# A change to a kernel

A Trainium2 kernel in raw Bass. Each change is traced through the code before it is run; then its result is given, and at the end why.

## The inputs

From the reference program:

~~~python
kernel_name = 'mk_cond_seq_d1_seqx_r2_45b632'
~~~

The reference program's inputs, by name, type and shape:

~~~text
x: float32 [2, 2048, 512]
cond_1024: float32 [2, 512]
L0_cond_Wqkv: float32 [512, 1536]
L0_cond_Wproj: float32 [512, 512]
L0_cond_bproj: float32 [512]
L0_cond_W1: float32 [512, 2048]
L0_cond_b1: float32 [2048]
L0_cond_W2: float32 [2048, 512]
L0_cond_b2: float32 [512]
L0_cond_g1: float32 [512]
L0_cond_be1: float32 [512]
L0_cond_g2: float32 [512]
L0_cond_be2: float32 [512]
L0_cond_Wada: float32 [512, 3072]
L0_cond_bada: float32 [3072]
~~~

## The kernel

This version passes the check below. Parts that the changes do not touch are left out, as marked.

~~~python
from contextlib import ExitStack
import concourse.bass as bass
from concourse import mybir
F32 = mybir.dt.float32
F32R = mybir.dt.float32r
BF16 = mybir.dt.bfloat16
ACT = mybir.ActivationFunctionType
ALU = mybir.AluOpType
AX = mybir.AxisListType
P = 128
BATCH, SEQ, D = 2, 2048, 512
HEADS, HD = 16, 32
HID = 4 * D
TOK = BATCH * SEQ
KT = D // P
HT = HID // P
CH = 512
NCH = TOK // CH
TT = CH // P
GH = P // HD
NG = BATCH * HEADS // GH
KEYT = SEQ // P
QC = SEQ // CH
SCALE = float(HD) ** -0.5
EPS = 1e-5
NEG = -1e30
LOWEST = -3e38
# ... lines 28 to 30 left out
def raw(ap):
    return ap.bitcast(F32)
def terms(a_hi, a_lo, b_hi, b_lo):
    return ((a_hi, b_hi), (a_lo, b_hi), (a_hi, b_lo))
def await_count(eng, carrier, sem, value):
    eng.wait_ge(sem, value)
    eng.sem_inc(carrier, 1)
class Common:
    def __init__(self, nc, ctx):
        def sb(name, shape, dt=F32):
            return ctx.enter_context(nc.sbuf_tensor(name, shape, dt))
        def dram(name, shape):
            return nc.dram_tensor(name, shape, F32, kind="Internal").ap()
        self.ident = sb("ident", [P, P])
# ... lines 45 to 47 left out
        self.ones = sb("ones", [P, P])
        self.vcol = sb("vcol", [P, V_ROWS])
        self.cond_t = sb("cond_t", [P, KT, BATCH])
        self.mod = sb("mod", [P, BATCH, 24])
        self.aff1 = sb("aff1", [P, BATCH, 2, KT])
        self.aff2 = sb("aff2", [P, BATCH, 2, KT])
# ... lines 54 to 60 stand in the diff
def wave(eng, body, pairs, last_differs=True):
    with eng.Fori(0, pairs - 1) as i:
        for u in range(2):
            body(2 * i + u, u, True)
    for u in range(2):
        body(2 * (pairs - 1) + u, u, u == 0)
def newton_rstd(nc, dve, link, ve, sd, r, t):
    link(nc.vector.reciprocal(r, sd))
    link(nc.vector.tensor_tensor(t, r, r, ALU.mult))
    link(nc.vector.tensor_tensor(t, t, ve, ALU.mult))
    link(nc.vector.tensor_scalar(t, t, -0.5, 1.5, ALU.mult, ALU.add))
    link(nc.vector.tensor_tensor(r, r, t, ALU.mult))
def phase_qkv(nc, K, x, cond, wada, bada, vecs, wqkv):
    with ExitStack() as ctx:
        def sb(name, shape, dt=F32):
            return ctx.enter_context(nc.sbuf_tensor(name, shape, dt))
        def pb(name, shape):
            return ctx.enter_context(nc.psum_tensor(name, shape, F32))
        def sem(name):
            return ctx.enter_context(nc.semaphore(name))
# ... lines 81 to 128 left out
        qk_stored = [sem(f"a_{n}_stored") for n in "qk"]
        v_stored = sem("a_v_stored")
        chain = sem("a_dve_chain")
        held = sem("a_wait_carrier")
        block = ctx.enter_context(nc.Block())
        @block.sync
        def _(sp):
            sp.dma_start(cnd[:, 0, :], cond).then_inc(v_loaded, 16)
            for at, v in vecs:
                n = v.shape[0] // P
                sp.dma_start(vrow[at:at + n, :], v.rearrange("(t p) -> t p", p=P)).then_inc(v_loaded, 16)
# ... lines 140 to 142 left out
            with nc.sync.Fori(0, NCH // 2) as i:
                for u in range(2):
                    n = 2 * i + u
                    await_count(sp, held, x_free, n + 1)
                    sp.dma_start(xs[:, u, :, :],
                                 x[bass.ds(n * CH, CH), :].rearrange("(t p) d -> p t d", p=P)).then_inc(x_loaded[u], 16)
        @block.gpsimd
        def _(pool):
            nc.gpsimd.memset(K.ident[:, :], 0.0).then_inc(c_ready, 1)
# ... lines 152 to 154 left out
            nc.gpsimd.memset(K.ones[:, :], 1.0).then_inc(c_ready, 1)
# ... lines 156 to 163 left out
        def _(act):
            act.wait_ge(v_loaded, 16 * (1 + len(vecs)))
            nc.scalar.activation(cnd[:, 1, :], cnd[:, 0, :], ACT.Exp, scale=-1.0).then_inc(silu_e, 1)
            act.wait_ge(w_loaded, 16 * KT)
            for t in range(KT):
                nc.scalar.activation(w_hi[:, t, :], w_raw[:, t, :], ACT.Copy).then_inc(w_hi_ready, 1)
# ... lines 170 to 172 left out
            def body(n, u, more):
                if more:
                    std(n + 1)
                for j in range(2 * KT):
                    act.wait_ge(acc_ready, NT * n + j + 1 + 1)
                    nc.scalar.activation(st_hi[:, j // KT, j % KT, :], acc[j % 4][:, :], ACT.Copy).then_inc(hi_ready, 1)
# ... lines 179 to 184 left out
                for half in range(2):
                    act.wait_ge(qk_stored[half], 32 * (n + 1))
                act.wait_ge(v_stored, 16 * (n + 1))
            def store_qk(n, half):
                act.wait_ge(acc_free, NT * n + KT * (half + 1) + 4)
                for part, st in enumerate((st_hi, st_lo)):
                    act.dma_start(K.qk[half, part, :, bass.ds(n * CH, CH)].rearrange("(t p) n -> p t n", p=P),
                                  raw(st[:, half, :, :])).then_inc(qk_stored[half], 16)
# ... lines 193 to 195 left out
        def _(dve):
# ... lines 197 to 204 left out
            nc.vector.tensor_tensor(cnd[:, 2, :], cnd[:, 1, :], cnd[:, 0, :], ALU.mult).then_inc(silu_r, 1)
# ... lines 206 to 218 left out
            for t in range(KT):
                dve.wait_ge(w_hi_ready, t + 1)
                nc.vector.tensor_tensor(w_lo[:, t, :], w_raw[:, t, :], raw(w_hi[:, t, :]), ALU.subtract).then_inc(w_split, 1)
            dve.sem_inc(x_free, 2)
            dve.sem_inc(tp_free, 2)
            dve.sem_inc(acc_free, 4)
            base = links[0]
            CHAINS = 7
            def norm(n, u):
                at = [0]
                def lk(ins):
                    at[0] += 1
                    ins.then_inc(chain, 1)
                    dve.wait_ge(chain, n * CHAINS + base + at[0])
# ... lines 233 to 236 left out
                dve.sem_inc(held, 1)
# ... lines 238 to 240 left out
                nc.vector.tensor_scalar(ve[:, :], mv[:, :, 1], EPS, None, ALU.add).then_inc(var_ready, 1)
# ... lines 242 to 244 left out
                for t in range(TT):
                    nc.vector.tensor_scalar(xn[:, t, :], xs[:, u, t, :], mv[:, t, 0:1], rstd[:, t:t + 1],
                                            ALU.subtract, ALU.mult).then_inc(xn_ready, 1)
                dve.wait_ge(xn_ready, TT * (n + 1))
                dve.sem_inc(x_free, 1)
            def modulate(n, u, t):
                b = n // (NCH // BATCH)
                dve.wait_ge(tp_ready, n * KT + t + 1 + 1)
                nc.vector.tensor_scalar(y32[:, t % 2, :], tp[t % 2][:, :], aff(b, 0, t), aff(b, 1, t),
                                        ALU.mult, ALU.add).then_inc(tp_free, 1)
# ... lines 255 to 257 left out
                nc.vector.tensor_tensor(xm_lo[:, u, t, :], y32[:, t % 2, :], raw(xm_hi[:, u, t, :]),
                                        ALU.subtract).then_inc(xm_ready, 1)
            def aff(b, which, t):
                if isinstance(b, int):
                    return K.aff1[:, b, which, t:t + 1]
                return K.aff1[:, bass.ds(b, 1), which, t:t + 1]
            def body(n, u, more):
                if more:
                    norm(n + 1, 1 - u)
                    dve.wait_ge(acc_ready, NT * n + 1)
                for j in range(NT):
                    if more and 0 <= j - AHEAD < KT:
                        modulate(n + 1, 1 - u, j - AHEAD)
                    if j < 2 * KT:
                        dve.wait_ge(hi_ready, 2 * KT * n + j + 1)
                        nc.vector.tensor_tensor(st_lo[:, j // KT, j % KT, :], acc[j % 4][:, :],
                                                raw(st_hi[:, j // KT, j % KT, :]), ALU.subtract).then_inc(acc_free, 1)
# ... lines 275 to 279 left out
                dve.sem_inc(v_ready, 1)
# ... lines 281 to 285 left out
        def _(pe):
            pe.wait_ge(c_ready, 9)
            pe.wait_ge(v_loaded, 16 * (1 + len(vecs)))
            nc.tensor.transpose(misc[:, 0:V_ROWS], vrow[:, :], K.ident[0:V_ROWS, 0:V_ROWS]).then_inc(small_pe, 1)
            pe.wait_ge(silu_r, 1)
            pe.wait_ge(small_dve, 1)
            for t in range(KT):
                ins = nc.tensor.transpose(misc[:, 64 + t * BATCH:64 + (t + 1) * BATCH], cnd[:, 2, t * P:(t + 1) * P],
                                          K.ident[0:BATCH, 0:BATCH])
# ... lines 295 to 302 left out
            pe.sem_inc(tp_ready, 1)
            pe.sem_inc(acc_ready, 1)
            def turn(n, t):
                pe.wait_ge(tp_free, n * KT + t + 1)
                if t == 0:
                    pe.wait_ge(xn_ready, TT * (n + 1))
                for s in range(TT):
                    ins = nc.tensor.transpose(tp[t % 2][:, s * P:(s + 1) * P], xn[:, s, t * P:(t + 1) * P], K.ident[:, :])
                ins.then_inc(tp_ready, 1)
            def body(n, u, more):
                pe.wait_ge(xm_ready, 2 * KT * (n + 1))
                for j in range(NT):
                    if more and 0 <= j - AHEAD < KT:
                        turn(n + 1, j - AHEAD)
                    pe.wait_ge(acc_free, NT * n + j + 1)
                    for t in range(KT):
                        if j < 2 * KT:
                            cols = slice(j * P, (j + 1) * P)
                            ops = terms(w_hi[:, t, cols], w_lo[:, t, cols], xm_hi[:, u, t, :], xm_lo[:, u, t, :])
                        else:
                            cols = slice((j - 2 * KT) * P, (j - 2 * KT + 1) * P)
                            ops = terms(xm_hi[:, u, t, cols], xm_lo[:, u, t, cols], w_hi[:, t, 2 * D:], w_lo[:, t, 2 * D:])
                        for k, (a, b) in enumerate(ops):
                            ins = nc.tensor.matmul(acc[j % 4][:, :], a, b, start=(t == 0 and k == 0),
                                                   stop=(t == KT - 1 and k == 2))
                    ins.then_inc(acc_ready, 1)
            for t in range(KT):
                turn(0, t)
            pe.wait_ge(w_split, KT)
# ... lines 332 to 375 stand in the diff
        def pb(name, shape):
            return ctx.enter_context(nc.psum_tensor(name, shape, F32))
        def sem(name):
# ... lines 379 to 401 stand in the diff
        m_ready = sem("b_m_ready")
        m_stored = sem("b_m_stored")
        mx_ready = sem("b_mx_ready")
        mx_free = sem("b_mx_free")
        mcol_ready = sem("b_mcol_ready")
        st_ready = sem("b_st_ready")
        exp_done = sem("b_exp_done")
        pv_done = sem("b_pv_done")
# ... lines 410 to 417 stand in the diff
        block = ctx.enter_context(nc.Block())
        def st_count(g, pairs):
            return 2 * L.NS * g + pairs + 1
        def exp_count(g, pairs):
            return 2 * L.NS * g + pairs + 2
        def pv_count(g, steps):
# ... lines 424 to 431 stand in the diff
                    body(2 * i + u, u, True)
            body(NG - 2, 0, True)
            body(NG - 1, 1, False)
        @block.sync
# ... lines 436 to 520 stand in the diff
            per_group(nc.sync, body)
        @block.gpsimd
        def _(pool):
# ... lines 524 to 622 stand in the diff
            pe.sem_inc(st_ready, 1)
# ... lines 624 to 708 stand in the diff
        def sb(name, shape, dt=F32):
            return ctx.enter_context(nc.sbuf_tensor(name, shape, dt))
        def pb(name, shape):
            return ctx.enter_context(nc.psum_tensor(name, shape, F32))
        def sem(name):
            return ctx.enter_context(nc.semaphore(name))
# ... lines 715 to 756 left out
        o_free = sem("p_o_free")
# ... lines 758 to 772 left out
        held = sem("c_wait_carrier")
        block = ctx.enter_context(nc.Block())
        @block.sync
        def _(sp):
            sp.dma_start(bias[:, :], bproj.rearrange("(a n) -> a n", a=1)).then_inc(w_loaded, 16)
            sp.dma_start(w_raw[:, :, :], wproj.rearrange("(t p) n -> p t n", p=P)).then_inc(w_loaded, 16)
            with nc.sync.Fori(0, NCH // 2) as i:
                for u in range(2):
                    n = 2 * i + u
                    b = n // (NCH // BATCH)
                    await_count(sp, held, o_free, n + 1)
                    sp.dma_start(o_in[:, u, :, :],
                                 K.o[bass.ds(b * KT, KT), :, bass.ds((n % (NCH // BATCH)) * CH, CH)].rearrange("g p n -> p g n")).then_inc(o_loaded[u], 16)
                    await_count(sp, held, x_free, n + 1)
                    sp.dma_start(xs[:, u, :, :],
                                 x[bass.ds(n * CH, CH), :].rearrange("(t p) d -> p t d", p=P)).then_inc(x_loaded[u], 16)
        @block.gpsimd
        def _(pool):
            pool.dma_start(ada[:, :, :], wada[:, M0 * P:M1 * P].rearrange("(t p) n -> p t n", p=P)).then_inc(ada_loaded, 16)
            def body(n, u):
                for t in range(KT):
# ... lines 794 to 796 left out
                    nc.gpsimd.tensor_tensor(o_lo[:, t, :], o_in[:, u, t, :], raw(o_hi[:, t, :]), ALU.subtract).then_inc(lo_ready, 1)
                pool.wait_ge(lo_ready, KT * (n + 1))
                pool.sem_inc(o_free, 1)
            pool.sem_inc(o_free, 2)
# ... lines 801 to 804 left out
        def _(act):
            act.wait_ge(w_loaded, 32)
            nc.scalar.activation(bias_hi[:, :], bias[:, :], ACT.Copy).then_inc(w_hi_ready, 1)
            nc.scalar.activation(w_hi[:, :, :], w_raw[:, :, :], ACT.Copy).then_inc(w_hi_ready, 1)
            def high(n, u):
                act.wait_ge(o_loaded[u], 16 * (n // 2) + 16)
                act.wait_ge(acc_ready, TT * n + 1)
                for t in range(KT):
                    nc.scalar.activation(o_hi[:, t, :], o_in[:, u, t, :], ACT.Copy).then_inc(hi_ready, 1)
            def body(n, u, more):
# ... lines 815 to 822 left out
                for hl, t in enumerate((xm_hi, xm_lo)):
                    act.dma_start(K.xm2[hl, :, bass.ds(n * CH, CH)].rearrange("(t p) n -> p t n", p=P),
                                  raw(t[:, :, :])).then_inc(xm_stored, 16)
                act.wait_ge(x2_stored[u], 16 * (n // 2) + 16)
                act.sem_inc(x_free, 1)
                act.wait_ge(xm_stored, 32 * (n + 1))
                act.sem_inc(xm_free, 1)
            act.sem_inc(x_free, 2)
            act.sem_inc(xm_free, 1)
# ... lines 832 to 834 left out
        def _(dve):
# ... lines 836 to 869 left out
            def body(n, u, more):
                at = [0]
# ... lines 872 to 913 left out
        def _(pe):
# ... lines 915 to 928 left out
            def project(n):
                for s in range(TT):
# ... lines 931 to 933 left out
                    cols = slice(s * P, (s + 1) * P)
# ... lines 935 to 952 left out
def phase_mlp(nc, K, w1, w2, b2, out):
    with ExitStack() as ctx:
        def sb(name, shape, dt=F32):
            return ctx.enter_context(nc.sbuf_tensor(name, shape, dt))
        def pb(name, shape):
            return ctx.enter_context(nc.psum_tensor(name, shape, F32))
        def sem(name):
            return ctx.enter_context(nc.semaphore(name))
# ... lines 961 to 996 left out
        held = sem("m_wait_carrier")
        block = ctx.enter_context(nc.Block())
        @block.sync
        def _(sp):
# ... lines 1001 to 1015 left out
        def _(pool):
            pass
        @block.scalar
        def _(act):
            act.wait_ge(b_loaded, 16)
            nc.scalar.activation(bias_hi[:, :], bias[:, :], ACT.Copy).then_inc(bias_ready, 1)
            for i in range(2 * NP):
                act.wait_ge(w_loaded, 16 * (i + 1))
                dst = (w1_hi if i % 2 == 0 else w2_hi)[:, i // 2, :, :]
# ... lines 1025 to 1035 left out
        def _(dve):
# ... lines 1037 to 1061 left out
        def _(pe):
# ... lines 1063 to 1065 left out
            def multiply(n, j):
# ... lines 1067 to 1072 left out
                for s in range(TT):
                    cols = slice(s * P, (s + 1) * P)
# ... lines 1075 to 1084 left out
            with nc.tensor.Fori(0, NCH) as n:
                pe.wait_ge(xm_loaded, 16 * (n + 1))
                for j in range(HT + LAG):
                    if j < HT:
                        pe.wait_ge(hid_free, HT * n + j + 1)
                        cols = slice((j % KT) * P, (j % KT + 1) * P)
# ... lines 1091 to 1103 left out
        K = Common(nc, ctx)
# ... lines 1105 to 1115 left out
def kernel(**inputs):
# ... lines 1117 to 1122 left out
    for name in _INS:
        a = _np.ascontiguousarray(inputs[name])
        arrays[f"in_{name}_dram"] = a
        args.append(nc.dram_tensor(f"in_{name}_dram", a.shape, _mybir.dt.from_np(a.dtype), kind="ExternalInput").ap())
    for i, (shape, dtype) in enumerate(_OUTS):
        dt = _mybir.dt.from_np(_np.dtype(dtype))
        args.append(nc.dram_tensor(f"out_{i}_dram", shape, dt, kind="ExternalOutput").ap())
# ... lines 1130 to 1132 left out
~~~

## The check

Each version is built for the chip and then run in the instruction-level simulator with its race detector on. The run must end, and the outputs must be finite and agree with the reference within bounds. A version can fail by a data race, a semaphore race, a deadlock, NaN or inf, wrong values, a read of memory that it has not written, or a refusal by the build. The simulator fills memory that was never written with NaN and refuses most reads of bytes that still belong to an earlier tile. The race detector takes semaphore waits and drains, with what follows from them, as order. Queue order serves between TensorE's matmuls and transposes, except in the row-tile case below; on another engine it does not order a compute instruction's write after an earlier compute instruction's read, whatever the distance. It also counts as data races, when nothing orders them, two engines on one PSUM bank and 32-partition quadrant, reads included; two matmuls from different row tiles of one tiling mode into one bank and quadrant; and two Pool instructions in which different Q7 cores both read or both write the same 16 partitions, the cores being counted from each operand's start partition. A wait on an engine's compute instruction covers its earlier compute instructions. Most reads of SBUF or PSUM bytes last written under another tensor's name are refused, padding included.

## Change 1, to the kernel above

~~~diff
--- before.py
+++ after.py
@@ -54,7 +54,7 @@
         self.gate = sb("gate", [P, 2, BATCH, D])
         self.qk = dram("qk_scratch", (2, 2, D, TOK))
         self.v = dram("v_scratch", (TOK, D))
-        self.m = dram("m_scratch", (NG, 2, GH * KEYT, P))
+        self.m = dram("m_scratch", (QC, 2, GH * CH))
         self.o = dram("o_scratch", (NG, P, SEQ))
         self.x2 = dram("x2_scratch", (TOK, D))
         self.xm2 = dram("xm2_scratch", (2, D, TOK))
@@ -332,44 +332,74 @@
             wave(nc.tensor, body, NCH // 2)
 class Plan:
     def __init__(self):
-        self.steps = [(c, kt) for c in range(QC) for kt in range((c + 1) * TT)]
+        self.order = list(range(QC))[::-1]
+        self.steps = [(pos, kt) for pos, c in enumerate(self.order) for kt in range((c + 1) * TT)]
         self.NS = len(self.steps)
-        self.first = [self.steps.index((c, 0)) for c in range(QC)]
-        self.last = [self.steps.index((c, (c + 1) * TT - 1)) for c in range(QC)]
-        self.jobs = [(h, qt, kc, min(CH, (qt + 1) * P - kc * CH))
-                     for h in range(GH) for qt in range(KEYT) for kc in range(qt // TT + 1)]
-        self.NJ = len(self.jobs)
-        self.JOBS = self.NJ + 2
-        self.adds, done = [], 0
+        self.last = [self.steps.index((pos, (c + 1) * TT - 1)) for pos, c in enumerate(self.order)]
+        LATER = 3
+        self.batch = [[(pos, h, t, kc, min(CH, (c * TT + t + 1) * P - kc * CH))
+                       for kc in range(c + 1)[::-1] for h in range(GH) for t in range(TT)]
+                      for pos, c in enumerate(self.order)]
+        self.opening = self.batch[0] + [0]
+        self.items = []
+        for pos in (*range(1, QC), 0):
+            start = len(self.items)
+            self.items += self.batch[pos]
+            if pos != 1:
+                self.items.insert(start + LATER, (pos or QC) - 1)
+        self.items.append(0)
+        self.NI = len(self.items)
+        DIRECT = 4
+        self.adds, self.opens, done, held = [], set(), 0, None
         self.released = []
-        for s, (c, kt) in enumerate(self.steps):
-            if c >= 1 and kt >= 2:
+        for s, (pos, kt) in enumerate(self.steps):
+            if self.direct(s, DIRECT):
+                self.released.append(done)
+                continue
+            if kt == 1:
+                self.released.append(done + 1)
+            else:
                 done += 1
                 self.adds.append(s)
-            self.released.append(done + 1 if c >= 1 and kt == 1 else done)
+                self.released.append(done)
         self.NA = done
-        weight = [CH - max(0, kt - c * TT) * P for c, kt in self.steps]
-        FROM, TO = 2, self.NS - 4
+        weight = [self.width(s) for s in range(self.NS)]
+        FROM, TO = 1, self.NS - 4
         span = sum(weight[FROM:TO])
-        cost = sum(w + 64 for *_, w in self.jobs)
-        self.jobs_at, at, spent, passed = [[] for _ in self.steps], 0, 0, 0
+        price = [P if isinstance(it, int) else it[4] + 64 for it in self.items]
+        total, spent, at, passed = sum(price), 0, 0, 0
+        self.items_at = [[] for _ in self.steps]
         for s in range(FROM, TO):
             passed += weight[s]
-            while at < self.NJ and (spent + (self.jobs[at][3] + 64) / 2) * span <= passed * cost:
-                self.jobs_at[s].append(at)
-                spent += self.jobs[at][3] + 64
+            while at < self.NI - 1 and (spent + price[at] / 2) * span <= passed * total:
+                self.items_at[s].append(at)
+                spent += price[at]
                 at += 1
-        while at < self.NJ:
-            self.jobs_at[TO - 1].append(at)
-            at += 1
-        self.turns_at = TO + 1
+        self.items_at[TO - 1] += range(at, self.NI - 1)
+        self.items_at[TO + 1].append(self.NI - 1)
+    def direct(self, s, every=4):
+        pos, kt = self.steps[s]
+        return pos == QC - 1 or kt % every == 0
     def mid(self, s):
-        c, kt = self.steps[s]
-        return max(0, kt - c * TT) * P
+        pos, kt = self.steps[s]
+        return max(0, kt - self.order[pos] * TT) * P
+    def width(self, s):
+        return CH - self.mid(s)
+    def stream(self, s, more):
+        if s >= self.NS:
+            return []
+        return [i for i in self.items_at[s] if more or self.group(0, i) == 0]
+    def group(self, g, i):
+        it = self.items[i]
+        return g + (1 if (it if isinstance(it, int) else it[0]) == 0 else 0)
+    def through(self, pos):
+        return self.items.index(self.batch[pos][-1]) + 1
 def phase_attention(nc, K):
     L = Plan()
     ROWS, MROWS = 3 * HD, 3 * HD + 2
     BUF = 4
+    INV = 4
+    MROW = GH * TT
     with ExitStack() as ctx:
         def sb(name, shape, dt=F32):
             return ctx.enter_context(nc.sbuf_tensor(name, shape, dt))
@@ -379,23 +409,22 @@
             return ctx.enter_context(nc.semaphore(name))
         k_st = sb("k_st", [P, 2, GH, SEQ], F32R)
         q_st = sb("q_st", [P, 2, GH, CH], F32R)
-        qx_st = sb("qx_st", [P, 2, SEQ], F32R)
+        qx_st = sb("qx_st", [P, 2, GH, CH], F32R)
         v_sb = sb("v_sb", [P, 2, KEYT, P])
         prob = sb("prob", [P, BUF, GH, CH])
         psum_k = sb("psum_k", [P, 2, GH, CH])
-        rinv = sb("rinv", [P, CH])
+        o_raw = sb("o_raw", [P, 2, 2, CH])
         o_sb = sb("o_sb", [P, 2, CH])
-        part = sb("part", [P, GH, KEYT, QC])
-        mcol = sb("mcol", [P, GH * KEYT])
-        m_hi = sb("m_hi", [GH * KEYT // 2, 2, P], F32R)
-        m_lo = sb("m_lo", [GH * KEYT // 2, 2, P], F32R)
+        part = sb("part", [P, 2, MROW, QC])
+        mcol = sb("mcol", [P, 2, MROW])
+        m_hi = sb("m_hi", [MROW, 2, P], F32R)
+        m_lo = sb("m_lo", [MROW, 2, P], F32R)
         st = [pb(f"st{i}", [P, 2, CH]) for i in range(2)]
         mx = [pb(f"mx{i}", [P, CH]) for i in range(2)]
         o_ps = pb("o_ps", [P, CH])
         r_ps = pb("r_ps", [P, CH])
         ones_ready = sem("b_ones_ready")
-        part_ready = sem("b_part_ready")
-        k_loaded = [[sem(f"b_k_loaded{u}{h}") for h in range(GH)] for u in range(2)]
+        k_loaded = [[sem(f"b_k_loaded{u}{kc}") for kc in range(QC)] for u in range(2)]
         v_loaded = [sem(f"b_v_loaded{u}") for u in range(2)]
         q_loaded = [sem(f"b_q_loaded{u}") for u in range(2)]
         qx_loaded = [sem(f"b_qx_loaded{u}") for u in range(2)]
@@ -410,8 +439,9 @@
         pool_added = sem("b_pool_added")
         dve_added = sem("b_dve_added")
         o_ready = sem("b_o_ready")
-        o_free = sem("b_o_free")
-        rinv_ready = sem("b_rinv_ready")
+        o_copied = sem("b_o_copied")
+        inverted = sem("b_inverted")
+        o_done = sem("b_o_done")
         o_stored = [sem(f"b_o_stored{u}") for u in range(2)]
         o_sb_free = sem("b_o_sb_free")
         held = sem("b_wait_carrier")
@@ -424,8 +454,12 @@
             return L.NS * g + steps + BUF
         def add_count(g, n):
             return L.NA * g + n + L.NA
-        def o_reuse(g, c):
-            return QC * g + 1 + (2 if c == 3 else 0)
+        def item_count(g, n):
+            return len(L.opening) + L.NI * g + n
+        def slot(i):
+            return (len(L.opening) + i) % 2
+        def o_reuse(g, pos):
+            return QC * g + 1 + (1 if pos == 2 else 0)
         def per_group(eng, body):
             with eng.Fori(0, NG // 2 - 1) as i:
                 for u in range(2):
@@ -436,85 +470,84 @@
         def _(sp):
             def place(g):
                 return g // (HEADS // GH), g % (HEADS // GH)
-            def load_k(g, u, h):
+            def load_k(g, u, kc):
                 b, gg = place(g)
+                cols = slice(kc * CH, (kc + 1) * CH)
                 for row, hl in enumerate((0, 1, 0)):
-                    sp.dma_start(raw(k_st[row * HD:(row + 1) * HD, u, h, :]),
-                                 K.qk[1, hl, bass.ds(gg * P + h * HD, HD), bass.ds(b * SEQ, SEQ)]).then_inc(k_loaded[u][h], 16)
-            def load_qx(g, h):
+                    sp.dma_start(raw(k_st[row * HD:(row + 1) * HD, u, :, cols]),
+                                 K.qk[1, hl, bass.ds(gg * P, P), bass.ds(b * SEQ + kc * CH, CH)]
+                                 .rearrange("(h r) n -> r h n", r=HD)).then_inc(k_loaded[u][kc], 16)
+            def load_queries(g, pos, dst, loaded):
                 b, gg = place(g)
                 for row, hl in enumerate((0, 0, 1)):
-                    sp.dma_start(raw(qx_st[row * HD:(row + 1) * HD, h % 2, :]),
-                                 K.qk[0, hl, bass.ds(gg * P + h * HD, HD), bass.ds(b * SEQ, SEQ)]).then_inc(qx_loaded[h % 2], 16)
+                    sp.dma_start(raw(dst[row * HD:(row + 1) * HD, pos % 2, :, :]),
+                                 K.qk[0, hl, bass.ds(gg * P, P), bass.ds(b * SEQ + L.order[pos] * CH, CH)]
+                                 .rearrange("(h r) n -> r h n", r=HD)).then_inc(loaded[pos % 2], 16)
+            def load_qx(g, pos):
+                load_queries(g, pos, qx_st, qx_loaded)
             def load_v(g, u):
                 b, gg = place(g)
                 sp.dma_start(v_sb[:, u, :, :],
                              K.v[bass.ds(b * SEQ, SEQ), bass.ds(gg * P, P)].rearrange("(t p) d -> p t d", p=P)).then_inc(v_loaded[u], 16)
-            def load_q(g, c):
-                b, gg = place(g)
-                for row, hl in enumerate((0, 0, 1)):
-                    sp.dma_start(raw(q_st[row * HD:(row + 1) * HD, c % 2, :, :]),
-                                 K.qk[0, hl, bass.ds(gg * P, P), bass.ds(b * SEQ + c * CH, CH)]
-                                 .rearrange("(h r) n -> r h n", r=HD)).then_inc(q_loaded[c % 2], 16)
-                m = K.m[g, :, :, :] if isinstance(g, int) else K.m[bass.ds(g, 1), :, :, :].rearrange("g a r n -> (g a) r n")
-                sp.dma_start(raw(q_st[ROWS:MROWS, c % 2, :, :]),
-                             m.rearrange("a (h c t) n -> a h c (t n)", h=GH, c=QC)[:, :, c, :]).then_inc(q_loaded[c % 2], 16)
-            def store_m(g):
-                await_count(sp, held, m_ready, 4 * (g + 1))
-                for half in range(2):
-                    rows = slice(half * GH * KEYT // 2, (half + 1) * GH * KEYT // 2)
-                    for hl, t in enumerate((m_hi, m_lo)):
-                        dst = K.m[g, hl, rows, :] if isinstance(g, int) else K.m[bass.ds(g, 1), hl, rows, :].rearrange("g r n -> (g r) n")
-                        sp.dma_start(dst, raw(t[:, half, :])).then_inc(m_stored, 16)
-                await_count(sp, held, m_stored, 64 * (g + 1))
-            def store_o(g, c):
-                await_count(sp, held, rinv_ready, 2 * (QC * g + c + 1))
-                dst = K.o[g, :, c * CH:(c + 1) * CH] if isinstance(g, int) else \
-                    K.o[bass.ds(g, 1), :, c * CH:(c + 1) * CH].rearrange("g r n -> (g r) n")
-                sp.dma_start(dst, o_sb[:, c % 2, :]).then_inc(o_stored[c % 2], 16)
-            def stored_o(g, c):
-                await_count(sp, held, o_stored[c % 2], 16 * (2 * g + c // 2 + 1))
+            def store_m_load_q(g, pos):
+                load_queries(g, pos, q_st, q_loaded)
+                await_count(sp, held, m_ready, 2 * (QC * g + pos + 1))
+                for hl, t in enumerate((m_hi, m_lo)):
+                    sp.dma_start(K.m[pos, hl, :].rearrange("(r n) -> r n", n=P), raw(t[:, pos % 2, :])).then_inc(m_stored, 16)
+                await_count(sp, held, m_stored, 32 * (QC * g + pos + 1) + 64)
+                sp.dma_start(raw(q_st[ROWS:MROWS, pos % 2, :, :]),
+                             K.m[pos, :, :].rearrange("a (h n) -> a h n", h=GH)).then_inc(q_loaded[pos % 2], 16)
+            def jobs_done(g, pos):
+                await_count(sp, held, mx_ready, item_count(g, L.through(pos)))
+            def steps_done(g, pos):
+                await_count(sp, held, st_ready, st_count(g, 2 * (L.last[pos] + 1)))
+            def store_o(g, pos):
+                await_count(sp, held, o_done, QC * g + pos + 1 + 2)
+                c = L.order[pos]
+                sp.dma_start(K.o[bass.ds(g, 1), :, c * CH:(c + 1) * CH].rearrange("g r n -> (g r) n"),
+                             o_sb[:, pos % 2, :]).then_inc(o_stored[pos % 2], 16)
+            def stored_o(g, pos):
+                await_count(sp, held, o_stored[pos % 2], 16 * (2 * g + pos // 2 + 1))
                 sp.sem_inc(o_sb_free, 1)
-            for h in range(GH):
-                load_k(0, 0, h)
-                if h < 2:
-                    load_qx(0, h)
+            sp.sem_inc(m_stored, 64)
+            load_qx(0, 0)
+            for kc in range(QC)[::-1]:
+                load_k(0, 0, kc)
+            load_qx(0, 1)
             load_v(0, 0)
-            for h in range(2, GH):
-                await_count(sp, held, mx_ready, (h - 1) * L.NJ // GH)
-                load_qx(0, h)
-            store_m(0)
-            load_q(0, 0)
+            await_count(sp, held, mx_ready, len(L.batch[0]))
+            load_qx(0, 2)
+            store_m_load_q(0, 0)
             def body(g, u, more):
-                await_count(sp, held, st_ready, st_count(g, 0))
-                load_q(g, 1)
                 if more:
-                    for h in range(2):
-                        load_qx(g + 1, h)
-                        load_k(g + 1, 1 - u, h)
-                    for h in range(2, GH):
-                        load_k(g + 1, 1 - u, h)
+                    await_count(sp, held, st_ready, st_count(g, 0))
+                    for kc in range(QC)[::-1]:
+                        load_k(g + 1, 1 - u, kc)
                     await_count(sp, held, pv_done, pv_count(g, 0))
                     load_v(g + 1, 1 - u)
-                await_count(sp, held, st_ready, st_count(g, 2 * (L.last[0] + 1)))
-                load_q(g, 2)
+                jobs_done(g, 1)
+                load_qx(g, 3)
+                store_m_load_q(g, 1)
+                jobs_done(g, 2)
+                if more:
+                    load_qx(g + 1, 0)
+                steps_done(g, 0)
+                store_m_load_q(g, 2)
                 store_o(g, 0)
-                await_count(sp, held, st_ready, st_count(g, 2 * (L.last[1] + 1)))
-                load_q(g, 3)
+                jobs_done(g, 3)
+                if more:
+                    load_qx(g + 1, 1)
                 stored_o(g, 0)
-                if more:
-                    await_count(sp, held, mx_ready, L.JOBS * (g + 1) + L.NJ // GH)
-                    load_qx(g + 1, 2)
+                steps_done(g, 1)
+                store_m_load_q(g, 3)
                 store_o(g, 1)
                 if more:
-                    await_count(sp, held, mx_ready, L.JOBS * (g + 1) + 2 * L.NJ // GH)
-                    load_qx(g + 1, 3)
+                    jobs_done(g, 0)
+                    load_qx(g + 1, 2)
+                    steps_done(g, 2)
+                    store_m_load_q(g + 1, 0)
                 stored_o(g, 1)
                 store_o(g, 2)
-                if more:
-                    store_m(g + 1)
-                    await_count(sp, held, st_ready, st_count(g, 2 * (L.last[2] + 1)))
-                    load_q(g + 1, 0)
                 stored_o(g, 2)
                 store_o(g, 3)
                 stored_o(g, 3)
@@ -524,99 +557,118 @@
             nc.gpsimd.memset(raw(k_st[ROWS:MROWS, :, :, :]), 1.0).then_inc(ones_ready, 1)
             pool.sem_inc(pool_added, L.NA)
             def body(g, u, more):
-                n = 0
-                for s in L.adds:
-                    c, kt = L.steps[s]
+                for n, s in enumerate(L.adds):
+                    pos, kt = L.steps[s]
                     m = L.mid(s)
-                    n += 1
-                    dst = psum_k[:, c % 2, 0:GH - 1, m:]
+                    dst = psum_k[:, pos % 2, 0:GH - 1, m:]
                     pool.wait_ge(exp_done, exp_count(g, 2 * s + 2))
                     if kt == 2:
-                        pool.wait_ge(o_ready, o_reuse(g, c))
+                        pool.wait_ge(o_ready, o_reuse(g, pos))
                         src = prob[:, (s - 1) % BUF, 0:GH - 1, m:]
                     else:
-                        pool.wait_ge(pool_added, add_count(g, n - 1))
+                        pool.wait_ge(pool_added, add_count(g, n))
                         src = dst
                     nc.gpsimd.tensor_tensor(dst, src, prob[:, s % BUF, 0:GH - 1, m:], ALU.add).then_inc(pool_added, 1)
             per_group(nc.gpsimd, body)
         @block.scalar
         def _(act):
             act.sem_inc(exp_done, 2)
+            act.sem_inc(o_done, 2)
+            act.sem_inc(o_copied, 1)
+            def exps(g, s):
+                m = L.mid(s)
+                act.wait_ge(pv_done, pv_count(g, s + 1 - BUF))
+                n = L.released[s - BUF] if s >= BUF else L.released[s - BUF] - L.NA
+                act.wait_ge(pool_added, add_count(g, n))
+                act.wait_ge(dve_added, add_count(g, n))
+                for p in range(2):
+                    act.wait_ge(st_ready, st_count(g, 2 * s + p + 1))
+                    nc.scalar.activation(prob[:, s % BUF, 2 * p:2 * p + 2, m:], st[p][:, :, m:], ACT.Exp,
+                                         scale=SCALE).then_inc(exp_done, 1)
+            def copy(g, pos):
+                act.wait_ge(pv_done, pv_count(g, L.last[pos] + 1))
+                act.wait_ge(o_done, QC * g + pos + 1)
+                nc.scalar.activation(o_raw[:, pos % 2, 0, :], o_ps[:, :], ACT.Copy).then_inc(o_copied, 1)
+                act.wait_ge(o_ready, QC * g + pos + 1 + 1)
+                nc.scalar.activation(o_raw[:, pos % 2, 1, :], r_ps[:, :], ACT.Copy).then_inc(o_copied, 1)
             def body(g, u, more):
-                for s in range(L.NS):
-                    m = L.mid(s)
-                    for p in range(2):
-                        if p == 0:
-                            act.wait_ge(pv_done, pv_count(g, s + 1 - BUF))
-                            n = L.released[s - BUF] if s >= BUF else L.released[s - BUF] - L.NA
-                            act.wait_ge(pool_added, add_count(g, n))
-                            act.wait_ge(dve_added, add_count(g, n))
-                        act.wait_ge(st_ready, st_count(g, 2 * s + p + 1))
-                        nc.scalar.activation(prob[:, s % BUF, 2 * p:2 * p + 2, m:], st[p][:, :, m:], ACT.Exp,
-                                             scale=SCALE).then_inc(exp_done, 1)
+                for s in range(1, L.NS + 1):
+                    if s < L.NS:
+                        exps(g, s)
+                    elif more:
+                        exps(g + 1, 0)
+                    if s - 1 in L.last:
+                        copy(g, L.last.index(s - 1))
+            exps(0, 0)
             per_group(nc.scalar, body)
         @block.vector
         def _(dve):
             dve.sem_inc(dve_added, L.NA)
             dve.sem_inc(mx_free, 2)
-            dve.sem_inc(o_free, 1)
-            nc.vector.memset(part[:, :, :, :], LOWEST).then_inc(part_ready, 1)
-            dve.wait_ge(part_ready, 1)
-            def job(g, j):
-                h, qt, kc, w = L.jobs[j]
-                dve.wait_ge(mx_ready, L.JOBS * g + j + 1)
-                nc.vector.tensor_reduce(part[:, h, qt, kc:kc + 1], mx[j % 2][:, 0:w], AX.X, ALU.max).then_inc(mx_free, 1)
-            def turns(g):
-                dve.wait_ge(mx_free, L.JOBS * g + L.NJ + 2)
-                nc.vector.tensor_reduce(mcol[:, :], part[:, :, :, :].rearrange("p h q k -> p (h q) k"),
-                                        AX.X, ALU.max).then_inc(mcol_ready, 1)
-                for half in range(2):
-                    j = L.NJ + half
-                    dve.wait_ge(mx_ready, L.JOBS * g + j + 1)
-                    m = mx[j % 2][0:GH * KEYT // 2, 0:P]
-                    nc.vector.tensor_scalar(m_hi[:, half, :], m, -1.0, None, ALU.mult).then_inc(m_ready, 1)
-                    dve.wait_ge(m_ready, 4 * g + 2 * half + 1)
-                    nc.vector.scalar_tensor_tensor(out=m_lo[:, half, :], in0=m, scalar=-1.0, in1=raw(m_hi[:, half, :]),
-                                                   op0=ALU.mult, op1=ALU.subtract).then_inc(m_ready, 1)
-                    dve.wait_ge(m_ready, 4 * g + 2 * half + 2)
-                    dve.sem_inc(mx_free, 1)
-            def finish(g, c):
-                dve.wait_ge(o_ready, QC * g + c + 1 + 1)
-                nc.vector.reciprocal(rinv[:, :], r_ps[:, :]).then_inc(rinv_ready, 1)
-                dve.wait_ge(rinv_ready, 2 * (QC * g + c) + 1)
-                dve.wait_ge(o_sb_free, QC * g + c + 1)
-                nc.vector.tensor_tensor(o_sb[:, c % 2, :], o_ps[:, :], rinv[:, :], ALU.mult).then_inc(rinv_ready, 1)
-                dve.wait_ge(rinv_ready, 2 * (QC * g + c) + 2)
-                dve.sem_inc(o_free, 1)
+            def item(g, pre, it, bank):
+                if isinstance(it, int):
+                    return turn(g, pre, it, bank)
+                pos, h, t, kc, w = it
+                dve.wait_ge(mx_ready, pre + 1)
+                nc.vector.tensor_reduce(part[:, pos % 2, h * TT + t, kc:kc + 1], mx[bank][:, 0:w], AX.X, ALU.max).then_inc(mx_free, 1)
+                if it is L.batch[pos][-1]:
+                    dve.wait_ge(mx_free, pre + 1 + 2)
+                    nc.vector.tensor_reduce(mcol[:, pos % 2, :], part[:, pos % 2, :, 0:L.order[pos] + 1],
+                                            AX.X, ALU.max).then_inc(mcol_ready, 1)
+            def turn(g, pre, pos, bank):
+                n = QC * g + pos
+                dve.wait_ge(mx_ready, pre + 1)
+                dve.wait_ge(m_stored, 32 * n + 32)
+                m = mx[bank][0:MROW, 0:P]
+                nc.vector.tensor_scalar(m_hi[:, pos % 2, :], m, -1.0, None, ALU.mult).then_inc(m_ready, 1)
+                dve.wait_ge(m_ready, 2 * n + 1)
+                nc.vector.scalar_tensor_tensor(out=m_lo[:, pos % 2, :], in0=m, scalar=-1.0, in1=raw(m_hi[:, pos % 2, :]),
+                                               op0=ALU.mult, op1=ALU.subtract).then_inc(m_ready, 1)
+                dve.wait_ge(m_ready, 2 * n + 2)
+                dve.sem_inc(mx_free, 1)
+            def invert(g, pos, j):
+                r = o_raw[:, pos % 2, 1, j * CH // INV:(j + 1) * CH // INV]
+                dve.wait_ge(o_copied, 2 * (QC * g + pos) + 2 + 1)
+                nc.vector.reciprocal(r, r).then_inc(inverted, 1)
+            def finish(g, pos):
+                dve.wait_ge(inverted, INV * (QC * g + pos + 1))
+                dve.wait_ge(o_sb_free, QC * g + pos + 1)
+                nc.vector.tensor_tensor(o_sb[:, pos % 2, :], o_raw[:, pos % 2, 0, :], o_raw[:, pos % 2, 1, :],
+                                        ALU.mult).then_inc(o_done, 1)
             def add(g, s):
-                c, kt = L.steps[s]
                 if s not in L.adds:
                     return
-                m, n = L.mid(s), L.adds.index(s) + 1
-                dst = psum_k[:, c % 2, GH - 1, m:]
+                pos, kt = L.steps[s]
+                m, n = L.mid(s), L.adds.index(s)
+                dst = psum_k[:, pos % 2, GH - 1, m:]
                 dve.wait_ge(exp_done, exp_count(g, 2 * s + 2))
                 if kt == 2:
-                    dve.wait_ge(o_ready, o_reuse(g, c))
+                    dve.wait_ge(o_ready, o_reuse(g, pos))
                     src = prob[:, (s - 1) % BUF, GH - 1, m:]
                 else:
-                    dve.wait_ge(dve_added, add_count(g, n - 1))
+                    dve.wait_ge(dve_added, add_count(g, n))
                     src = dst
                 nc.vector.tensor_tensor(dst, src, prob[:, s % BUF, GH - 1, m:], ALU.add).then_inc(dve_added, 1)
             def body(g, u, more):
-                for s in range(L.NS + 2):
-                    if s - 2 in L.last:
-                        finish(g, L.last.index(s - 2))
-                    if more and s < L.NS:
-                        for j in L.jobs_at[s]:
-                            job(g + 1, j)
-                        if s == L.turns_at:
-                            turns(g + 1)
-                    if 1 <= s <= L.NS:
-                        add(g, s - 1)
+                for s in range(1, L.NS + 1):
+                    for pos in range(QC - 1):
+                        j = s - 2 - L.last[pos]
+                        if 0 <= j < INV:
+                            invert(g, pos, j)
+                        if j == INV:
+                            finish(g, pos)
+                    items = L.stream(s, more)
+                    for i in items[:2]:
+                        item(L.group(g, i), item_count(g, i), L.items[i], slot(i))
+                    add(g, s - 1)
+                    for i in items[2:]:
+                        item(L.group(g, i), item_count(g, i), L.items[i], slot(i))
+                for j in range(INV):
+                    invert(g, QC - 1, j)
+                finish(g, QC - 1)
             dve.sem_inc(o_sb_free, 2)
-            for j in range(L.NJ):
-                job(0, j)
-            turns(0)
+            for j, it in enumerate(L.opening):
+                item(0, j, it, j % 2)
             per_group(nc.vector, body)
         @block.tensor
         def _(pe):
@@ -624,85 +676,90 @@
             pe.sem_inc(pv_done, BUF)
             pe.sem_inc(o_ready, 1)
             pe.wait_ge(ones_ready, 1)
-            def job(g, u, j):
-                h, qt, kc, w = L.jobs[j]
-                if j % (L.NJ // GH) == 0:
-                    pe.wait_ge(k_loaded[u][h], 48 * (g // 2 + 1))
-                    pe.wait_ge(qx_loaded[h % 2], 48 * (2 * g + h // 2 + 1))
-                pe.wait_ge(mx_free, L.JOBS * g + j + 1)
-                out = mx[j % 2]
-                diagonal = (qt + 1) * P <= (kc + 1) * CH
-                ins = nc.tensor.matmul(out[:, 0:w], qx_st[0:ROWS, h % 2, qt * P:(qt + 1) * P],
+            def item(g, u, pre, it, bank):
+                pe.wait_ge(mx_free, pre + 1)
+                out = mx[bank]
+                if isinstance(it, int):
+                    pe.wait_ge(mcol_ready, QC * g + it + 1)
+                    nc.tensor.transpose(out[0:MROW, 0:P], mcol[:, it % 2, :], K.ident[:, :]).then_inc(mx_ready, 1)
+                    return
+                pos, h, t, kc, w = it
+                if it is L.batch[pos][0]:
+                    pe.wait_ge(qx_loaded[pos % 2], 48 * (2 * g + pos // 2 + 1))
+                if pos == 0 and h == t == 0:
+                    pe.wait_ge(k_loaded[u][kc], 48 * (g // 2 + 1))
+                diagonal = kc == L.order[pos]
+                ins = nc.tensor.matmul(out[:, 0:w], qx_st[0:ROWS, pos % 2, h, t * P:(t + 1) * P],
                                        k_st[0:ROWS, u, h, kc * CH:kc * CH + w], start=True, stop=not diagonal)
                 if diagonal:
                     ins = nc.tensor.matmul(out[:, w - P:w], K.ident_bf[:, :], K.mask_qk[:, :], start=False, stop=True)
                 ins.then_inc(mx_ready, 1)
-            def turns(g):
-                pe.wait_ge(mcol_ready, g + 1)
-                for half in range(2):
-                    j = L.NJ + half
-                    pe.wait_ge(mx_free, L.JOBS * g + j + 1)
-                    nc.tensor.transpose(mx[j % 2][0:GH * KEYT // 2, 0:P], mcol[:, half * GH * KEYT // 2:(half + 1) * GH * KEYT // 2],
-                                        K.ident[:, :]).then_inc(mx_ready, 1)
-            def scores(g, u, s):
-                c, kt = L.steps[s]
+            def stream_item(g, u, i):
+                mine = L.group(0, i) == 0
+                item(L.group(g, i), u if mine else 1 - u, item_count(g, i), L.items[i], slot(i))
+            def scores(g, u, s, between=lambda p: None):
+                pos, kt = L.steps[s]
                 m = L.mid(s)
+                masked = kt >= L.order[pos] * TT
                 if kt == 0:
-                    pe.wait_ge(q_loaded[c % 2], 64 * (2 * g + c // 2 + 1))
+                    pe.wait_ge(q_loaded[pos % 2], 64 * (2 * g + pos // 2 + 1))
                 for p in range(2):
                     pe.wait_ge(exp_done, exp_count(g, 2 * s + p - 1))
                     for h in (2 * p, 2 * p + 1):
                         out = st[p][:, h % 2, :]
                         ins = nc.tensor.matmul(out[:, m:], k_st[0:MROWS, u, h, kt * P:(kt + 1) * P],
-                                               q_st[0:MROWS, c % 2, h, m:], start=True, stop=kt < c * TT)
-                        if kt >= c * TT:
+                                               q_st[0:MROWS, pos % 2, h, m:], start=True, stop=not masked)
+                        if masked:
                             ins = nc.tensor.matmul(out[:, m:m + P], K.ident_bf[:, :], K.mask_kq[:, :], start=False, stop=True)
                     ins.then_inc(st_ready, 1)
+                    between(p)
             def product(g, u, s):
-                c, kt = L.steps[s]
+                pos, kt = L.steps[s]
                 m = L.mid(s)
-                end = s == L.last[c]
+                end = s == L.last[pos]
                 if s == 0:
                     pe.wait_ge(v_loaded[u], 16 * (g // 2 + 1))
                 if kt == 0:
-                    pe.wait_ge(o_free, QC * g + c + 1)
+                    pe.wait_ge(o_copied, 2 * (QC * g + pos) + 1)
                 pe.wait_ge(exp_done, exp_count(g, 2 * s + 2))
                 for h in range(GH):
                     rows = slice(h * HD, (h + 1) * HD)
                     ins = nc.tensor.matmul(o_ps[rows, m:], v_sb[:, u, kt, rows], prob[:, s % BUF, h, m:],
                                            start=(kt == 0), stop=end)
-                if c == 0 or kt == 0:
+                if L.direct(s):
                     for h in range(GH):
                         ins = nc.tensor.matmul(r_ps[h * HD:(h + 1) * HD, m:], K.ones[:, 0:HD], prob[:, s % BUF, h, m:],
                                                start=(kt == 0), stop=end)
                 ins.then_inc(pv_done, 1)
-                if end and c == 0:
+                if end and pos == QC - 1:
                     pe.wait_ge(pv_done, pv_count(g, s + 1))
                     pe.sem_inc(o_ready, 1)
-            def total(g, c):
-                n = L.adds.index(L.last[c]) + 1
+            def total(g, pos):
+                n = L.adds.index(L.last[pos]) + 1
                 pe.wait_ge(pool_added, add_count(g, n))
                 pe.wait_ge(dve_added, add_count(g, n))
                 for h in range(GH):
-                    ins = nc.tensor.matmul(r_ps[h * HD:(h + 1) * HD, :], K.ones[:, 0:HD], psum_k[:, c % 2, h, :],
+                    ins = nc.tensor.matmul(r_ps[h * HD:(h + 1) * HD, :], K.ones[:, 0:HD], psum_k[:, pos % 2, h, :],
                                            start=False, stop=True)
                 ins.then_inc(o_ready, 1)
             def body(g, u, more):
-                for s in range(L.NS + 2):
-                    if s - 2 in L.last[1:]:
+                for s in range(1, L.NS + 1):
+                    if s - 2 in L.last[:-1]:
                         total(g, L.last.index(s - 2))
+                    items = L.stream(s, more)
+                    def between(p):
+                        for i in items[p:p + 1]:
+                            stream_item(g, u, i)
                     if s < L.NS:
-                        scores(g, u, s)
-                        if more:
-                            for j in L.jobs_at[s]:
-                                job(g + 1, 1 - u, j)
-                            if s == L.turns_at:
-                                turns(g + 1)
-                    if 1 <= s <= L.NS:
-                        product(g, u, s - 1)
-            for j in range(L.NJ):
-                job(0, 0, j)
-            turns(0)
+                        scores(g, u, s, between)
+                    elif more:
+                        scores(g + 1, 1 - u, 0)
+                    product(g, u, s - 1)
+                    for i in items[2:]:
+                        stream_item(g, u, i)
+            for j, it in enumerate(L.opening):
+                item(0, 0, j, it, j % 2)
+            scores(0, 0, 0)
             per_group(nc.tensor, body)
 def phase_project(nc, K, x, wada, wproj, bproj):
     with ExitStack() as ctx:
~~~

### Trace

1. The diff, in order.
   - `self.m` shrinks to (QC, 2, GH*CH).
   - `Plan` reverses the chunk order. It builds batches, an `opening` list, an `items` stream, `adds`, `released`, `items_at`, and the helpers `stream`, `group` and `through`.
   - Buffers: `qx_st` is reshaped and `o_raw` replaces `rinv`. `part`, `mcol`, `m_hi` and `m_lo` become two-slot by `pos`.
   - Semaphores: `k_loaded` goes per `kc`. `o_copied`, `inverted` and `o_done` replace `o_free` and `rinv_ready`; `part_ready` goes.
   - Counts: `item_count`, `slot`, `o_reuse`.
   - SP: loads, M store/reload and O stores are re-sequenced.
   - Pool: adds follow the new `adds` list. ACT: `exps` runs one step ahead, and `copy` evacuates `o_ps` and `r_ps`.
   - DVE: `item`, `turn`, `invert`, `finish`, `add`. PE: `item`, `stream_item`, `scores`, `product`, `total`.

2. Plan numbers. QC=4, TT=4, GH=4 and NG=8, so `order`=[3,2,1,0]. Steps are 16+12+8+4, giving NS=40 and `last`=[15,27,35,39]. Batch sizes are 64, 48, 32 and 16. `opening` has 65 entries.
   - pos 1 takes indices 0..47 with no insert.
   - pos 2 starts at 48, and turn 1 is inserted at 51; length is then 81.
   - pos 3 starts at 81, and turn 2 is inserted at 84; length 98.
   - pos 0 starts at 98, and `(pos or QC) - 1` = 3 is inserted at 101; length 163.
   - The final 0 sits at 163, so NI=164.

3. Space. `o_raw` is 8 KiB where `rinv` was 2 KiB, while `part` falls from 1 KiB to 512 B and `mcol` from 256 to 128 B. `qx_st` stays 16 KiB. The large attention buffers sum to 64+16+16+16+32+16+8+4 = 172 KiB, and the printed common tensors add around 10 KiB. The Trainium skill's SBUF page gives about 208 KiB usable, so space is no concern.

4. Can the query slots be overwritten early? qx slot 1 for (g,3) loads after `jobs_done(g, 1)`. Slot 0 for (g+1,0) loads after `jobs_done(g, 2)`, slot 1 for (g+1,1) after `jobs_done(g, 3)`, and slot 0 for (g+1,2) after `jobs_done(g, 0)`, whose `through(0)` is 163. q_st slot 0 is reloaded after `steps_done(g, 0)` or `steps_done(g, 2)`, and slot 1 for (g,3) after `steps_done(g, 1)`. For (g,1), pos-1 items of g follow all scores of g-1 on PE, and `jobs_done(g, 1)` covers that.

5. Is M's DRAM scratch reused safely? `turn` waits `m_stored` >= 32n+32. With the initial 64 and 32 per earlier n, that requires stores through n-2, freeing the `m_hi`/`m_lo` slot. SP waits 32(n+1)+64 before reloading, which is every store so far. A row of `K.m[pos]` is rewritten a group later, after PE has waited `q_loaded` for the earlier load and then transposed the new maxima; `m_ready` carries that to SP.

6. Is `part` overwritten while the earlier `mcol` reduce still reads it? Pos 3 writes slot 1 from item 81. Turn 1 at item 51 waited `mcol_ready` on PE, and DVE then waited that turn's `mx_ready`, so the read is ordered. Turn 2 at 84 does the same for slot 0 before pos 0 at 98. The removed `LOWEST` memset is not missed: the reduce reads `0:L.order[pos] + 1`, exactly the columns the batch writes.

7. Output path. PE's `product` at `kt == 0` waits `o_copied` >= 2n+1; with the initial 1, both copies of the previous chunk are done. `copy` waits `pv_done` for `o_ps` and `o_ready` for `r_ps`, separating PE and ACT on those banks. `o_raw` reuse waits `o_done` >= n+1, meaning `finish` of n-2 with the initial 2. `psum_k` slot 0 at pos 2 waits 4g+2, which is total 0 complete. Each is closed by its wait.

8. Do items arrive in time in a middle group? Total price is 80384 and span 15616. Turn 1 lands near step 10 and is needed at 16. Turn 2 lands near 18, needed at 28. Turn 3 lands near 20, needed at 36. Turn 0 is at `TO + 1` = 37, ahead of `scores(g + 1, 1 - u, 0)` at s=40. Full groups run all 164 indices, so `item_count(g,n)` = 65+164g+n equals the number of prior items.

9. The last trip is `body(NG - 1, 1, False)` with g=7. `stream` keeps `if more or self.group(0, i) == 0`. Do the counts still hold when items are filtered?
   - Indices 98, 99 and 100 are pos-0 tuples: `group` returns 1, so they are dropped.
   - Index 101 is the integer 3: `group` returns 0, so it is kept.
   - Its predecessors are therefore three fewer than its index says, yet `item_count(7, 101)` = 65+1148+101 = 1314 still counts them.

10. PE at that item executes `pe.wait_ge(mx_free, pre + 1)`, needing 1315. `mx_free` gets `dve.sem_inc(mx_free, 2)`, then one per job or turn in `item` and `turn`. Executed items before it: 65 + 7*164 + 98 = 1311. The most `mx_free` can reach is 1313. The `mcol` reduce increments `mcol_ready`, adding nothing.

11. Can anything else raise it? DVE filters with the same `stream`, and for item 101 waits `mx_ready` >= 1315, while PE has issued only 1311 increments. All increments of both semaphores lie in the printed PE and DVE code. PE thus stops at this turn, short by two, and DVE stops behind it.

12. Consequences. The `m_ready` of turn 3, which SP's `store_m_load_q(7, 3)` needs, never comes, and ACT runs out of scores. Groups 0 to 6 are unaffected because their pos-0 items do run. The loop gives g=0..5, and `body(NG - 2, 0, True)` gives g=6.

13. Weighing. Buffer reuse, PSUM sharing and space all close on printed waits. The one fault is certain on every schedule: in the last group turn 3 stands behind three skipped pos-0 jobs but waits a count that includes them. The forecast is a hang, with PE waiting for `mx_free` 1315 against a maximum of 1313.

Verdict before the run: it deadlocks (chance of passing: 3 in 100).

### Result

The version deadlocked.

~~~text
DeadlockException: Deadlock detected!
simulate(): machine quiescent with 7 timeline(s) still parked — deadlock:
  Core 0: DVE waits for PE, PE waits for SP, SP waits for DVE.
  The program has branches, so an instruction said to be still to come may never run.
  Core 0: DVE is stuck at I-6543 (TensorReduce, kernel.py:613): b_mx_ready (Sem145) is 302 and must be >= 303. PE I-8111 (Matmult, kernel.py:695) adds 1 on each pass of its loop, and PE is stuck in that loop at I-10256; 590 more instructions would add to it.
  Core 0: PE is stuck at I-10256 (RegisterAlu, just before kernel.py:710): b_q_loaded1 (Sem140) is 128 and must be >= 192. SP I-2038 (DMACopy, kernel.py:483) adds 16 on each pass of its loop, and SP is stuck in that loop at I-2226; 31 more instructions would add to it.
  Core 0: SP is stuck at I-2226 (EventSemaphore, just before kernel.py:507): b_o_done (Sem156) is 5 and must be >= 6. DVE I-5782 (TensorTensor, kernel.py:636) adds 1 on each pass of its loop, and DVE is stuck in that loop at I-6543; 11 more instructions would add to it.
  Core 0: ACT is stuck at I-4053 (Activation, kernel.py:586): b_st_ready (Sem148) is 113 and must be >= 114. PE I-8097 (Matmult, kernel.py:710) adds 1 on each pass of its loop, and PE is stuck in that loop at I-10256; 317 more instructions would add to it.
  Core 0: PL is stuck at I-2963 (EventSemaphore, just before kernel.py:571): b_exp_done (Sem149) is 114 and must be >= 120. ACT I-3230 (Activation, kernel.py:586) adds 1 on each pass of its loop, and ACT is stuck in that loop at I-4053; 317 more instructions would add to it.
~~~

## Trying a fix

SP wants `b_o_done` at 6 and it is 5. `store_o(0, 3)` waits for 0+3+1+2 = 6: two initial counts and four finishes. DVE wants `b_mx_ready` 303 = 65+164+73+1, so it has left group 0 after only three. In its `body`, `finish` runs at `j == INV`, with j = s-2-`L.last[pos]`. For pos 2 that is s = 2+35+4 = 41, but `range(1, L.NS + 1)` ends at 40. So `o_sb` for pos 2 is never written, SP never reloads `q_st`, and PE stays at `b_q_loaded1` 192. Finishing at `INV - 1` puts pos 2 at s=40 after its last inversion, and needs no extra trip. Step 9's miscount in group 7 is real too: turn 3 must precede the skipped pos-0 jobs, which keeps counts and banks contiguous.

~~~diff
--- before.py
+++ after.py
@@ -347,5 +347,5 @@
             self.items += self.batch[pos]
             if pos != 1:
-                self.items.insert(start + LATER, (pos or QC) - 1)
+                self.items.insert(start + (LATER if pos else 0), (pos or QC) - 1)
         self.items.append(0)
         self.NI = len(self.items)
@@ -656,5 +656,5 @@
                         if 0 <= j < INV:
                             invert(g, pos, j)
-                        if j == INV:
+                        if j == INV - 1:
                             finish(g, pos)
                     items = L.stream(s, more)
~~~

Every group now makes four finishes in order, at s=20, 32, 40 and after the loop, each behind its `inverted` wait. Turn 3 moves to index 98, so group 7 keeps exactly indices 0 to 98 and `item_count` and `slot` agree with what ran. NI and `through(0)` stay 164 and 163. PE now waits `mcol_ready` straight after job 97, which DVE can supply without later PE work. Group 7 was never reached, so a hidden fault there is the main risk. Chance of passing: 86 in 100.

The patched version passed the check.

The run confirms that the two hunks together end both waits; neither hunk was tested alone, and the patched version was not run on a chip. The patch cures the faults. It gives up the three jobs that `LATER` put before turn 3, so PE may wait there for `mcol_ready`. "SP never reloads `q_st`" is too wide: it never reaches `store_m_load_q(1, 1)`. "Must precede" is too strong: counting only issued items could also serve.

## Why change 1 failed

Each position owes one `finish`, because `store_o` waits a running count of them. An offset past `L.last[pos]` therefore has to stay within the loop for the latest position that uses it, or that work has to be done after the loop, as position 3's is. Before the change `finish` came at `s - 2 in L.last`, the latest at s=41, and `for s in range(L.NS + 2)` ran through 41. The change spread the work over `INV` more trips and ended the loop one trip earlier.

`store_o(0, 2)` was let through on the count that position 3 supplied, so the shortage showed one store later.

The second rule: a wait taken from an index in `items` holds only if everything before that index was issued. The old jobs had one number each and were skipped as whole groups, so no gap arose.

The code fixes the count, so a chip would hang as well.

The trace in hindsight. The forecast was right, but the reported hang has another cause than the one traced. Step 11 decided the trace. Its fault is real by recount (1315 needed, at most 1313), was not run because the hang came in group 1, and is absent from the patched version, where turn 3 stands at index 98, ahead of the skipped jobs.

Step 7, "Each is closed by its wait": false for `o_raw`; `finish` of position 2 never runs, so `o_done` counts three finishes per group instead of four.

Step 12, "Groups 0 to 6 are unaffected": group 0 strands `store_o(0, 3)`.

Step 13, "The one fault" and "Buffer reuse, PSUM sharing and space all close": there are two faults, and `o_raw` reuse does not close.

No step ran DVE's `invert`/`finish` schedule.

To carry over. When work is spread over later trips of a loop by an offset such as `s - 2 - L.last[pos]`, compute the trip of the last piece for every position and compare it with the loop's end; when a stream is filtered, compare each kept item's waited count with the items really issued before it.
